# A change to a kernel

A Trainium2 kernel in raw Bass. Each change is traced through the code before it is run; then its result is given, and at the end why.

## The inputs

From the reference program:

~~~python
kernel_name = 'mk_decoder_postln_d1_seqx_r8_07e46f'
~~~

The reference program's inputs, by name, type and shape:

~~~text
x: float32 [4, 256, 256]
ctx_1024: float32 [4, 256, 128]
L0_attn_w_qkv: float32 [6144, 256]
L0_attn_w_o: float32 [256, 2048]
L0_xattn_Wq: float32 [128, 128]
L0_xattn_bq: float32 [128]
L0_xattn_Wk: float32 [128, 128]
L0_xattn_bk: float32 [128]
L0_ffn_weight: float32 [256, 256]
L0_ffn_gate_w: float32 [8, 256]
L0_ffn_A_w: float32 [8, 16, 256]
L0_ffn_B_w: float32 [8, 256, 16]
~~~

## The kernel

This version passes the check below. Parts that the changes do not touch are left out, as marked.

~~~python
from contextlib import ExitStack
import concourse.bass as bass
from concourse import mybir
F32 = mybir.dt.float32
F32R = mybir.dt.float32r
ALU = mybir.AluOpType
ACT = mybir.ActivationFunctionType
AX = mybir.AxisListType
P = 128
BATCH, SEQ, DM = 4, 256, 256
HEADS, HD, WINDOW = 16, 128, 64
CTX = 128
EXPERTS, RANK = 8, 16
LORA_ALPHA = 16.0
EPS = 1e-5
SCALE = float(HD) ** -0.5
TOK = BATCH * SEQ
KT = DM // P
TILES = TOK // P
GROUPS = HEADS // 2
SLOTS = 4
HALVES = BATCH // 2
PASS = GROUPS * 2 // SLOTS
UNITS = HALVES * PASS * SLOTS
LAST_IT = HALVES * PASS - 1
PAIR = 2 * SEQ
S0 = SEQ // 2
S1 = SEQ - WINDOW
SW = S0 + S1
FW = DM + EXPERTS + EXPERTS * RANK
PIECE = 512
QK_H0, QK_H1, WV, WO = range(4)
WARM_UP = 13
LOADED = 16
def build(nc, x_nat, x_T, ctx_T, w_qk, w_v, w_o, cross_wT, ffn_T, lora_bT,
          rope_cos, rope_sin, score_mask, identity, below, out):
    ctx = ExitStack()
    with ctx:
        def sb(name, shape, dt=F32):
            return ctx.enter_context(nc.sbuf_tensor(name, shape, dt))
        def bank(name):
            return ctx.enter_context(nc.psum_tensor(name, [P, 512], F32))
        def sem(name):
            return ctx.enter_context(nc.semaphore(name))
        x_hi = sb("x_hi", [P, KT, TOK], F32R)
        x_lo = sb("x_lo", [P, KT, TOK], F32R)
        acc = sb("acc", [P, TILES, DM])
        stage = sb("stage", [P, 4, PIECE])
        ff_sb = sb("ff_sb", [P, 2, 2, FW])
        lora = sb("lora", [P, 2, 2, PAIR // 2])
        qk_hi = sb("qk_hi", [P, 2, 2, KT, HD], F32R)
        qk_lo = sb("qk_lo", [P, 2, 2, KT, HD], F32R)
        v_hi = sb("v_hi", [P, KT, HEADS * HD], F32R)
        v_lo = sb("v_lo", [P, KT, HEADS * HD], F32R)
# ... lines 55 to 66 left out
        mix_T = sb("mix_T", [P, BATCH, 2, SEQ])
        cosT = sb("cosT", [P, PAIR])
        sinT = sb("sinT", [P, PAIR])
        mask = sb("mask", [P, SW])
        ident = sb("ident", [P, P])
        cross_w = sb("cross_w", [P, 2 * CTX + 2])
        xq_w, xk_w, xbias = cross_w[:, 0:CTX], cross_w[:, CTX:2 * CTX], cross_w[:, 2 * CTX:]
        ffn_w = sb("ffn_w", [P, KT, FW])
        lora_b = sb("lora_b", [P, DM])
        tri = sb("tri", [P, EXPERTS * EXPERTS])
        nmin = sb("nmin", [P, 2, 2])
        carrier = sb("carrier", [1, 2 * SLOTS])
        rsum = sb("rsum", [P, 2, 2])
        rinv = sb("rinv", [P, 2, 2])
        xmax = sb("xmax", [P, BATCH, 2])
        xsum = sb("xsum", [P, BATCH, 2])
        xinv = sb("xinv", [P, BATCH, 2])
        stats = sb("stats", [P, TILES, 6])
        moments = sb("moments", [P, 3, TILES, 2])
        veps = sb("veps", [P, 3, TILES])
        rstd = sb("rstd", [P, 3, TILES])
        power = sb("power", [P, 2])
        nlmax = sb("nlmax", [P, TILES])
        lexp = sb("lexp", [P, TILES, EXPERTS])
        before = sb("before", [P, TILES, EXPERTS, 2, EXPERTS])
        rank = sb("rank", [P, TILES * EXPERTS])
        chosen = sb("chosen", [P, TILES, EXPERTS])
        gsum = sb("gsum", [P, TILES])
        ginv = sb("ginv", [P, TILES])
        x_first = rope[:, 0:2, :]
        x_second = energy[:, 0:2, :, :].rearrange("p a b n -> p a (b n)")
        ctx_sb = kr[:, :, :].rearrange("p a n -> p (a n)")
        flat_vals = vals[:, :, :, :, :].rearrange("p a b c n -> p (a b c n)")
        xq_sb, xk_sb = flat_vals[:, 0:TOK], flat_vals[:, TOK:2 * TOK]
        def x1_T(part):
            i, n = part
            return energy[:, i // 2 % 2, :, i % 2 * P:(i % 2 + n) * P]
        def x2_T(part):
            i, n = part
            return energy[:, 2 + i // 2 % 2, :, i % 2 * P:(i % 2 + n) * P]
        def ff(part):
            i, n = part
            return ff_sb[:, i // 2 % 2, i % 2:i % 2 + n, :]
        def lora_t(part):
            i, n = part
            return lora[:, 0, i // 2 % 2, i % 2 * P:(i % 2 + n) * P].rearrange("p (m n) -> p m n", n=P)
        def lora_tT(part):
            i, n = part
            return lora[:, 1, i // 2 % 2, i % 2 * P:(i % 2 + n) * P]
        def rows(part):
            i, n = part
            return acc[:, i:i + n, :]
        def residual_in_bank(part):
            return part[0] >= 4
        def end(part):
            return part[0] + part[1]
# ... lines 123 to 127 left out
        last_banks_T = [bank_t[0], bank_t[1], bank_t[0], bank_t[1]]
        bank_y = dict(zip(range(4, TILES), last_banks))
        bank_x1T = {0: bank_t[1], 2: bank_t[1]} | dict(zip(range(4, TILES), last_banks_T))
        bank_xm = {0: bank_q, 2: bank_q} | bank_y
        bank_x2T = {0: bank_t[0], 2: bank_k} | dict(zip(range(4, TILES), last_banks_T))
        bank_ff = {0: bank_s, 2: [bank_q, bank_k]} | {i: [bank_x2T[i]] for i in range(4, TILES)}
        bank_lT = {0: bank_t[0], 2: bank_k} | dict(zip(range(4, TILES), last_banks_T))
        bank_f = {0: bank_q, 2: bank_q} | bank_y
        ctx_in = [sem(f"ctx_in{i}") for i in range(2)]
        xT_in, tab_in, ffn_in = (sem(n) for n in ("xT_in", "tab_in", "ffn_in"))
        piece_in = [sem(f"piece_in{i}") for i in range(4)]
        hi_done = [sem(f"hi_done{i}") for i in range(4)]
        lo_done = [sem(f"lo_done{i}") for i in range(4)]
        xhi_done, x_split = sem("xhi_done"), sem("x_split")
        xT2_in = sem("xT2_in")
        zeroed = sem("zeroed")
        xproj_ready, xproj_copied = sem("xproj_ready"), sem("xproj_copied")
        energy_ready, xmax_done, xexp_done, xinv_done, energy_done = (
            sem(n) for n in ("energy_ready", "xmax_done", "xexp_done", "xinv_done", "energy_done"))
        mix_ready, mix_copied = sem("mix_ready"), sem("mix_copied")
        q_ready, k_ready, v_ready, v_copied = (sem(n) for n in ("q_ready", "k_ready", "v_ready", "v_copied"))
        q_scaled, k_scaled, q_rotated, k_rotated = (
            sem(n) for n in ("q_scaled", "k_scaled", "q_rotated", "k_rotated"))
        scores_ready, masked_done, exp_done, rinv_done, probs_done = (
            sem(n) for n in ("scores_ready", "masked_done", "exp_done", "rinv_done", "probs_done"))
        t_ready, t_copied, o_ready = sem("t_ready"), sem("t_copied"), sem("o_ready")
        head_hi_done, head_done = sem("head_hi_done"), sem("head_done")
        last_y_ready = sem("last_y_ready")
        y_ready, y_added = sem("y_ready"), sem("y_added")
        ln_moments = [sem(f"ln_moments{i}") for i in range(3)]
        ln_stats, ln_veps = sem("ln_stats"), sem("ln_veps")
        ln_rstd = [sem(f"ln_rstd{i}") for i in range(3)]
        x1_done, x1T_ready, x1T_copied = sem("x1_done"), sem("x1T_ready"), sem("x1T_copied")
        xm_ready, x2_summed, x2_done, x2T_ready, x2T_copied = (
            sem(n) for n in ("xm_ready", "x2_summed", "x2_done", "x2T_ready", "x2T_copied"))
        ff_ready, ff_copied, base_done, lmax_done, lexp_done, gate_step, lora_done = (
            sem(n) for n in ("ff_ready", "ff_copied", "base_done", "lmax_done", "lexp_done", "gate_step",
                             "lora_done"))
        lT_ready, lT_copied, f_ready, x3_summed, x3_done = (
            sem(n) for n in ("lT_ready", "lT_copied", "f_ready", "x3_summed", "x3_done"))
        out_done = sem("out_done")
        loop_half = [0]
        def back(it, slot, n):
            turns, slot = divmod(slot - n, SLOTS)
            return (it + turns if turns else it), slot
        def present(it, slot, n):
            return not isinstance(it, int) or 0 <= SLOTS * it + slot - n < UNITS
        def first(it):
            return isinstance(it, int) and it == 0
        def half_of(it):
            return it // PASS if isinstance(it, int) else loop_half[0]
        def group_of(it, slot):
            return it * 2 + (slot // 2 - GROUPS * half_of(it))
        def wait(eng, semaphore, it, slot, each, plus):
            value = it * (each * SLOTS) + (each * slot + plus)
            if not isinstance(value, int) or value > 0:
                eng.wait_ge(semaphore, value)
        def wait_piece(eng, semaphore, it, slot, each=1):
            eng.wait_ge(semaphore, it * (2 * each) + each * (slot // 2 + 1))
        def all_steps(eng, step):
            for slot in range(SLOTS):
                step(0, slot)
            loop_half[0] = 0
            with eng.Fori(1, PASS) as it:
                for slot in range(SLOTS):
                    step(it, slot)
            for slot in range(SLOTS):
                step(PASS, slot)
            loop_half[0] = 1
            with eng.Fori(PASS + 1, 2 * PASS - 1) as it:
                for slot in range(SLOTS):
                    step(it, slot)
            for slot in range(SLOTS):
                step(LAST_IT, slot)
        B0, B1 = (0, 2), (2, 2)
        T4, T5, T6, T7 = ((i, 1) for i in range(4, TILES))
        def first_of_second_half(it, slot):
            return isinstance(it, int) and it == PASS and slot == 0
        def last(it, slot, n):
            return isinstance(it, int) and it == LAST_IT and slot == n
        def staged(piece):
            if piece == WV:
                return stage[:, piece, :].rearrange("p (k n) -> p k n", k=KT)
            return stage[:, piece, :]
        def weight_part(piece, it, slot, part):
            if piece == WV:
                return (v_hi, v_lo)[part][:, :, bass.ds(group_of(it, slot) * (2 * HD), 2 * HD)]
            if piece == WO:
                return (o_hi, o_lo)[part][:, bass.ds(group_of(it, slot) * (2 * DM), 2 * DM)]
            return (qk_hi, qk_lo)[part][:, piece, :, :, :].rearrange("p a k n -> p (a k n)")
        block = ctx.enter_context(nc.Block())
        @block.sync
        def _(sp):
            def load(piece, n, g):
                src = (w_qk[g, :, 0:PIECE], w_qk[g, :, PIECE:2 * PIECE], w_v[g, :, :], w_o[g, :, :])[piece]
                if not isinstance(n, int) or n:
                    sp.wait_ge(lo_done[piece], n)
                sp.dma_start(stage[:, piece, :], src).then_inc(piece_in[piece], 16)
            sp.dma_start(ctx_sb[:, 0:PAIR], ctx_T[:, 0:PAIR]).then_inc(ctx_in[0], 16)
            sp.dma_start(cross_w[:, :], cross_wT).then_inc(ctx_in[0], 16)
            sp.dma_start(ctx_sb[:, PAIR:2 * PAIR], ctx_T[:, PAIR:2 * PAIR]).then_inc(ctx_in[1], 16)
            sp.dma_start(x_first, x_T[:, :, 0:PAIR]).then_inc(xT_in, 16)
            load(QK_H0, 0, 0)
            sp.dma_start(cosT[:, :], rope_cos).then_inc(tab_in, 16)
            sp.dma_start(sinT[:, :], rope_sin).then_inc(tab_in, 16)
            load(QK_H1, 0, 0)
            load(WV, 0, 0)
            sp.dma_start(mask[:, :], score_mask).then_inc(tab_in, 16)
            sp.dma_start(ident[:, :], identity).then_inc(tab_in, 16)
            load(WO, 0, 0)
            sp.dma_start(acc[:, :, :], x_nat).then_inc(y_added, LOADED)
            sp.dma_start(ffn_w[:, :, :], ffn_T).then_inc(ffn_in, 16)
            sp.dma_start(lora_b[:, :], lora_bT).then_inc(ffn_in, 16)
            sp.dma_start(tri[:, :], below).then_inc(ffn_in, 16)
            load(QK_H0, 1, 1)
            load(QK_H1, 1, 1)
            load(WV, 1, 1)
            sp.wait_ge(mix_ready, BATCH)
            sp.dma_start(x_second, x_T[:, :, PAIR:2 * PAIR]).then_inc(xT2_in, 16)
            load(QK_H0, 2, 2)
            load(WO, 1, 1)
            with sp.Fori(2, GROUPS - 1) as n:
                load(QK_H1, n, n)
                load(WV, n, n)
                load(QK_H0, n + 1, n + 1)
                load(WO, n, n)
            load(QK_H1, GROUPS - 1, GROUPS - 1)
            load(WV, GROUPS - 1, GROUPS - 1)
            load(QK_H0, GROUPS, 0)
            load(WO, GROUPS - 1, GROUPS - 1)
            with sp.Fori(0, GROUPS - 1) as g:
                load(QK_H1, g + GROUPS, g)
                load(QK_H0, g + (GROUPS + 1), g + 1)
            load(QK_H1, 2 * GROUPS - 1, GROUPS - 1)
            for part in (B0, B1, T4, T5, T6, T7):
                sp.wait_ge(x3_done, end(part))
                sp.dma_start(out[:, part[0]:end(part), :], rows(part)).then_inc(out_done, 16)
            sp.wait_ge(out_done, 16 * 6)
        @block.tensor
        def _(pe):
            def three_passes(dst, w, x, first, last):
                for n, (a, b) in enumerate(((0, 0), (0, 1), (1, 0))):
                    mm = pe.matmul(dst, w[a], x[b], start=first and n == 0, stop=last and n == 2)
                return mm
            def project(dst, what, it, slot):
                pair, j = half_of(it), slot % 2
                for k in range(KT):
                    mm = three_passes(dst[:, :], (qk_hi[:, j, what, k, :], qk_lo[:, j, what, k, :]),
                                      (x_hi[:, k, pair * PAIR:(pair + 1) * PAIR],
                                       x_lo[:, k, pair * PAIR:(pair + 1) * PAIR]), k == 0, k == KT - 1)
                return mm
            def q_project(it, slot):
                wait_piece(pe, lo_done[slot % 2], it, slot)
                wait(pe, q_scaled, it, slot, 1, 0)
                project(bank_q, 0, it, slot).then_inc(q_ready, 1)
            def k_project(it, slot):
                wait(pe, k_scaled, it, slot, 1, 0)
                project(bank_k, 1, it, slot).then_inc(k_ready, 1)
            def v_project(it, slot):
                if half_of(it) == 0:
                    wait_piece(pe, lo_done[WV], it, slot)
                if first(it):
                    wait(pe, v_copied, it, slot, 1, 0)
                else:
                    wait(pe, y_added, it, slot, 1, LOADED - 3)
                for m in range(2):
# ... lines 294 to 300 left out
            def scores(it, slot):
                wait(pe, q_rotated, it, slot, 1, 1)
                wait(pe, k_rotated, it, slot, 1, 1)
                q, k = qr[:, slot % 2, :], kr[:, slot % 2, :]
                for b in range(2):
                    wait(pe, masked_done, it, slot, 2, b - 1)
                    o = b * SEQ
                    pe.matmul(bank_s[b][:, 0:S0], q[:, o:o + P], k[:, o:o + P], start=True, stop=True)
                    pe.matmul(bank_s[b][:, S0:SW], q[:, o + P:o + SEQ], k[:, o + WINDOW:o + SEQ],
                              start=True, stop=True).then_inc(scores_ready, 1)
            def transposes(it, slot):
                for b in range(2):
                    wait(pe, probs_done, it, slot, 2, b + 1)
                    wait(pe, t_copied, it, slot, 2, b - 1)
                    t, p = bank_t[b], probs[:, b, :]
                    pe.transpose(t[:, 0:P], p[:, 0:P], ident[:, :])
                    pe.transpose(t[:, P:P + WINDOW], p[0:WINDOW, P:2 * P], ident[0:WINDOW, 0:WINDOW])
                    pe.transpose(t[:, P + WINDOW:SW], p[:, 2 * P:3 * P], ident[:, :]).then_inc(t_ready, 1)
# ... lines 319 to 330 left out
            def add_residual(part, bank, stop):
                return pe.matmul(bank[:, 0:DM], ident[:, :], acc[:, part[0], :], start=False, stop=stop)
            def last_out_project(part):
                i = part[0]
                pe.wait_ge(head_done, UNITS)
                c = (i - 4) * P
                for j in range(2):
                    o = ((GROUPS - 1) * 2 + j) * DM
                    mm = three_passes(bank_y[i][:, 0:DM],
                                      (head_hi[:, 2 + j, c:c + P], head_lo[:, 2 + j, c:c + P]),
                                      [w[:, o:o + DM] for w in (o_hi, o_lo)], j == 0, False)
                pe.wait_ge(y_added, LOADED + UNITS - 5 + i // 2)
                add_residual(part, bank_y[i], True).then_inc(last_y_ready, 1)
            def out_project(it, slot):
                pair, b = divmod(slot, 2)
# ... lines 346 to 348 left out
                if present(it, slot, -3):
                    wait(pe, v_copied, *back(it, slot, -3), 1, 1)
                else:
                    wait(pe, y_added, it, slot, 1, LOADED)
                for m in range(2):
# ... lines 354 to 360 left out
            def step(it, slot):
                if last(it, slot, 2):
                    pe.wait_ge(x2_summed, end(B0))
                if first_of_second_half(it, slot):
                    pe.wait_ge(x_split, 2)
                q_project(it, slot)
                k_project(it, slot)
                if last(it, slot, 1):
                    x1_transposes(B0)
                if last(it, slot, 3):
                    x1_transposes(B1)
                    lora_transposes(B0)
                if last(it, slot, 2):
                    x2_transposes(B0)
                if first(it) and slot == 0:
                    cross_energy()
# ... lines 377 to 380 left out
                if last(it, slot, 2):
                    pe.wait_ge(masked_done, 2 * (UNITS - 3))
                    feed_forward(B0)
                if last(it, slot, 1):
                    pe.wait_ge(x1T_copied, end(B0))
                if last(it, slot, 3):
                    pe.wait_ge(x1T_copied, end(B1))
                    pe.wait_ge(lT_copied, end(B0))
                if present(it, slot, 2):
                    transposes(*back(it, slot, 2))
                if first(it) and slot == 1:
                    pe.wait_ge(mix_copied, BATCH)
                if last(it, slot, 1):
                    pe.wait_ge(q_scaled, UNITS - 2)
                    cross_mix(B0)
                if last(it, slot, 2):
                    pe.wait_ge(ff_copied, end(B0))
                if last(it, slot, 3):
                    pe.wait_ge(q_scaled, UNITS)
                    lora_add(B0)
                if present(it, slot, 1):
                    scores(*back(it, slot, 1))
# ... lines 403 to 406 left out
            def cross_project():
                for n in range(4):
                    pe.wait_ge(ctx_in[n // 2], (32, 16)[n // 2])
                    w, o = (xq_w, xk_w)[n % 2], (n // 2) * PAIR
                    pe.matmul(proj_bank[n][:, :], w[:, :], ctx_sb[:, o:o + PAIR],
                              start=True, stop=True).then_inc(xproj_ready, 1)
            def cross_energy():
                pe.wait_ge(xproj_copied, 4)
                for b in range(BATCH):
                    for m in range(2):
                        o = b * SEQ
                        mm = pe.matmul(proj_bank[b][:, m * SEQ:(m + 1) * SEQ],
                                       xq_sb[:, o + m * P:o + (m + 1) * P], xk_sb[:, o:o + SEQ],
                                       start=True, stop=True)
                    mm.then_inc(energy_ready, 1)
            def cross_transposes():
                pe.wait_ge(tab_in, 64)
                for b in range(BATCH):
                    pe.wait_ge(energy_done, b + 1)
                    for k in range(2):
                        for m in range(2):
                            c = k * SEQ + m * P
                            mm = pe.transpose(proj_bank[b][:, c:c + P], energy[:, b, m, k * P:(k + 1) * P],
                                              ident[:, :])
                    mm.then_inc(mix_ready, 1)
            def transpose_part(part, dst):
                i, n = part
                for k in range(KT):
                    for m in range(n):
                        c = (k * n + m) * P
                        mm = pe.transpose(dst[:, c:c + P], acc[:, i + m, k * P:(k + 1) * P], ident[:, :])
                return mm
            def x1_transposes(part):
                pe.wait_ge(x1_done, end(part))
                transpose_part(part, bank_x1T[part[0]]).then_inc(x1T_ready, part[1])
            def cross_mix(part):
# ... lines 443 to 452 left out
            def x2_transposes(part):
                pe.wait_ge(x2_done, end(part))
                transpose_part(part, bank_x2T[part[0]]).then_inc(x2T_ready, part[1])
# ... lines 456 to 465 left out
            def last_gates(part):
                pe.wait_ge(x2T_copied, end(part))
                for k in range(KT):
                    mm = pe.matmul(bank_x2T[part[0]][:, DM:FW], x2_T(part)[:, k, :], ffn_w[:, k, DM:FW],
                                   start=(k == 0), stop=(k == KT - 1))
                mm.then_inc(ff_ready, 1)
            def last_dense(part):
                for k in range(KT):
                    pe.matmul(bank_f[part[0]][:, 0:DM], x2_T(part)[:, k, :], ffn_w[:, k, 0:DM],
                              start=(k == 0), stop=False)
                add_residual(part, bank_f[part[0]], False)
            def lora_transposes(part):
                i, n = part
                pe.wait_ge(lora_done, end(part))
                for m in range(n):
                    mm = pe.transpose(bank_lT[i][:, m * P:(m + 1) * P], lora_t(part)[:, m, :], ident[:, :])
                mm.then_inc(lT_ready, n)
            def lora_add(part):
                i, n = part
                pe.wait_ge(lT_copied, end(part))
                for m in range(n):
                    mm = pe.matmul(bank_f[i][:, m * DM:(m + 1) * DM], lora_tT(part)[:, m * P:(m + 1) * P],
                                   lora_b[:, :], start=not residual_in_bank(part), stop=True)
                mm.then_inc(f_ready, n)
# ... lines 490 to 497 left out
            transposes(LAST_IT, 2)
            pe.wait_ge(x3_summed, end(B0))
            cross_mix(B1)
            v_project(LAST_IT, 3)
# ... lines 502 to 529 left out
            last_gates(T5)
            pe.wait_ge(ff_copied, end(T4))
            x2_transposes(T6)
            last_dense(T5)
            pe.wait_ge(ff_copied, end(T5))
            x2_transposes(T7)
            last_gates(T6)
            last_dense(T6)
            pe.wait_ge(ff_copied, end(T6))
            lora_transposes(T4)
            last_gates(T7)
            lora_add(T4)
            last_dense(T7)
            pe.wait_ge(ff_copied, end(T7))
            lora_transposes(T5)
            lora_add(T5)
# ... lines 546 to 550 left out
        def _(dve):
            def q_scale(it, slot):
                rotate(it, slot, q_ready, q_rotated, bank_q, 0).then_inc(q_scaled, 1)
            def k_scale(it, slot):
                rotate(it, slot, k_ready, k_rotated, bank_k, 2).then_inc(k_scaled, 1)
            def rotate(it, slot, ready, rotated, src, n):
                wait(dve, ready, it, slot, 1, 1)
                wait(dve, rotated, it, slot, 1, 0)
                h = HD // 2
                dve.tensor_tensor(rope[:, n, :], src[:, :], cosT[:, :], ALU.mult)
                dve.tensor_tensor(rope[0:h, n + 1, :], src[h:HD, :], sinT[h:HD, :], ALU.mult)
                return dve.tensor_tensor(rope[h:HD, n + 1, :], src[0:h, :], sinT[0:h, :], ALU.mult)
            def mask_and_max(it, slot):
                for b in range(2):
                    wait(dve, scores_ready, it, slot, 2, b + 1)
                    wait(dve, exp_done, it, slot, 2, b - 1)
                    dve.memset(carrier[0:1, 2 * slot + b:2 * slot + b + 1], 0.0)
                    for t, (a, z) in enumerate(((0, S0), (S0, SW))):
                        last = dve.tensor_tensor_reduce(masked[:, b, a:z], bank_s[b][:, a:z], mask[:, a:z],
                                                        -SCALE, 3e38, ALU.add, ALU.min, nmin[:, b, t:t + 1])
                    last.then_inc(masked_done, 1)
            def normalise(it, slot):
                for b in range(2):
                    wait(dve, exp_done, it, slot, 2, b + 1)
                    dve.reciprocal(rinv[:, b, :], rsum[:, b, :]).then_inc(rinv_done, 1)
                    wait(dve, rinv_done, it, slot, 2, b + 1)
                    dve.tensor_scalar(probs[:, b, 0:S0], probs[:, b, 0:S0], rinv[:, b, 0:1], None, ALU.mult)
                    dve.tensor_scalar(probs[:, b, P + WINDOW:], probs[:, b, P + WINDOW:], rinv[:, b, 1:2],
                                      None, ALU.mult).then_inc(probs_done, 1)
            def head_low(it, slot):
                wait(dve, head_hi_done, it, slot, 1, 1)
                dve.tensor_tensor(head_lo[:, slot, :], bank_o[:, :], head_hi[:, slot, :].bitcast(F32),
                                  ALU.subtract).then_inc(head_done, 1)
            def add_output(it, slot):
                wait(dve, y_ready, it, slot, 1, 1)
                wait(dve, y_added, it, slot, 1, LOADED)
                sums = rows((4 * half_of(it) + 2 * (slot % 2), 2)).rearrange("p m n -> p (m n)")
                dve.tensor_tensor(sums, bank_vy[:, :], sums, ALU.add).then_inc(y_added, 1)
            def cross_max(b):
                dve.wait_ge(energy_ready, b + 1)
                dve.tensor_reduce(xmax[:, b, :], proj_bank[b][:, :].rearrange("p (m n) -> p m n", m=2),
                                  AX.X, ALU.max, negate=True).then_inc(xmax_done, 1)
            def cross_normalise(b):
                dve.wait_ge(xexp_done, b + 1)
                dve.reciprocal(xinv[:, b, :], xsum[:, b, :]).then_inc(xinv_done, 1)
                dve.wait_ge(xinv_done, b + 1)
                for m in range(2):
                    last = dve.tensor_scalar(energy[:, b, m, :], energy[:, b, m, :], xinv[:, b, m:m + 1],
                                             None, ALU.mult)
                last.then_inc(energy_done, 1)
            def split_x_first():
                dve.wait_ge(xT_in, 16)
                dve.tensor_copy(x_hi[:, :, 0:PAIR], x_first).then_inc(xhi_done, 1)
                dve.wait_ge(xhi_done, 1)
                dve.tensor_tensor(x_lo[:, :, 0:PAIR], x_first, x_hi[:, :, 0:PAIR].bitcast(F32),
                                  ALU.subtract).then_inc(x_split, 1)
            def step(it, slot):
# ... lines 608 to 616 left out
                if last(it, slot, 0):
                    norm_sums(0, B0)
                    norm_sums(0, B1)
                if last(it, slot, 1):
                    ln2_sums(B0)
                if last(it, slot, 2):
                    gating(B0)
                if last(it, slot, 3):
                    ln3_sums(B0)
                if present(it, slot, 1):
                    normalise(*back(it, slot, 1))
                if last(it, slot, 0):
                    norm_apply(0, B0, x1_done)
                if last(it, slot, 1):
                    norm_apply(1, B0, x2_done)
                if present(it, slot, 4):
                    add_output(*back(it, slot, 4))
                if present(it, slot, 2):
                    head_low(*back(it, slot, 2))
                if last(it, slot, 1):
                    norm_apply(0, B1, x1_done)
                if last(it, slot, 3):
                    norm_apply(2, B0, x3_done)
            counted = 0
            def summed(part, m):
                return bank_y[m][:, 0:DM] if residual_in_bank(part) else acc[:, m, :]
            def norm_sums(norm, part):
                nonlocal counted
                i, n = part
                for m in range(i, i + n):
                    dve.bn_stats(stats[:, m, :], summed(part, m)).then_inc(ln_stats, 1)
                counted += n
                dve.wait_ge(ln_stats, counted)
                for m in range(i, i + n):
                    last = dve.bn_aggr(moments[:, norm, m, :], stats[:, m, :])
                last.then_inc(ln_moments[norm], n)
            def norm_apply(norm, part, done):
                dve.wait_ge(ln_rstd[norm], end(part))
                for m in range(part[0], end(part)):
                    dve.tensor_scalar(acc[:, m, :], summed(part, m), moments[:, norm, m, 0:1],
                                      rstd[:, norm, m:m + 1], ALU.subtract, ALU.mult).then_inc(done, 1)
            def last_sums(norm, part, ready, value):
                dve.wait_ge(ready, value)
                norm_sums(norm, part)
            def ln2_sums(part):
                i, n = part
                dve.wait_ge(x1_done, end(part))
                dve.wait_ge(xm_ready, end(part))
                dve.tensor_tensor(rows(part), bank_xm[i][:, 0:n * DM].rearrange("p (m n) -> p m n", m=n),
                                  rows(part), ALU.add).then_inc(x2_summed, n)
                dve.wait_ge(x2_summed, end(part))
                norm_sums(1, part)
            gates = 0
            def counted_gate(instruction):
                nonlocal gates
                gates += 1
                instruction.then_inc(gate_step, 1)
                return gates
            def gating(part):
                (i, n), e8, z = part, EXPERTS, end(part)
                f = ff(part)
                logit = f[:, :, DM:DM + e8]
                dve.wait_ge(ff_copied, z)
                dve.tensor_reduce(nlmax[:, i:z], logit, AX.X, ALU.max, negate=True).then_inc(lmax_done, n)
                for t in range(i, z):
                    other = logit[:, t - i, :].unsqueeze(1).to_broadcast([P, e8, e8])
                    mine = logit[:, t - i, :].unsqueeze(2).to_broadcast([P, e8, e8])
                    larger, equal = before[:, t, :, 0, :], before[:, t, :, 1, :]
                    compared = counted_gate(dve.tensor_tensor(equal, other, mine, ALU.is_equal))
                    dve.tensor_tensor(larger, other, mine, ALU.is_gt)
                    dve.wait_ge(gate_step, compared)
                    made = counted_gate(dve.tensor_tensor(
                        equal, equal, tri[:, :].rearrange("p (e f) -> p e f", f=e8), ALU.mult))
                dve.wait_ge(gate_step, made)
                made = counted_gate(dve.tensor_reduce(
                    rank[:, i * e8:z * e8], before[:, i:z, :, :, :].rearrange("p m e t f -> p (m e) (t f)"),
                    AX.X, ALU.add))
                dve.wait_ge(lexp_done, z)
                dve.wait_ge(gate_step, made)
                for t in range(i, z):
                    made = counted_gate(dve.scalar_tensor_tensor(
                        chosen[:, t, :], rank[:, t * e8:(t + 1) * e8], 1.5, lexp[:, t, :], ALU.is_lt, ALU.mult,
                        accum_out=gsum[:, t:t + 1]))
                dve.wait_ge(gate_step, made)
                made = counted_gate(dve.reciprocal(ginv[:, i:z], gsum[:, i:z]))
                dve.wait_ge(gate_step, made)
                for t in range(i, z):
                    dve.scalar_tensor_tensor(lora_t(part)[:, t - i, :].rearrange("p (e r) -> p e r", e=e8),
                                             f[:, t - i, DM + e8:FW].rearrange("p (e r) -> p e r", e=e8),
                                             ginv[:, t:t + 1],
                                             chosen[:, t, :].unsqueeze(2).to_broadcast([P, e8, RANK]),
                                             ALU.mult, ALU.mult).then_inc(lora_done, 1)
            def ln3_sums(part):
                i, n = part
                dve.wait_ge(base_done, end(part))
                dve.wait_ge(f_ready, end(part))
                dve.tensor_tensor(rows(part), bank_f[i][:, 0:n * DM].rearrange("p (m n) -> p m n", m=n),
                                  rows(part), ALU.add).then_inc(x3_summed, n)
                dve.wait_ge(x3_summed, end(part))
                norm_sums(2, part)
            for b in range(2):
                dve.memset(probs[:, b, P:P + WINDOW], 0.0).then_inc(zeroed, 1)
            dve.memset(power[:, :], -0.5).then_inc(zeroed, 1)
            split_x_first()
            dve.wait_ge(x_split, 1)
            dve.wait_ge(tab_in, 64)
            all_steps(dve, step)
            mask_and_max(LAST_IT, 3)
            normalise(LAST_IT, 3)
            ln2_sums(B1)
            head_low(LAST_IT, 2)
            norm_apply(1, B1, x2_done)
            add_output(LAST_IT, 0)
            head_low(LAST_IT, 3)
            add_output(LAST_IT, 1)
            last_sums(0, T4, last_y_ready, 1)
            last_sums(0, T5, last_y_ready, 2)
            norm_apply(0, T4, x1_done)
            last_sums(0, T6, last_y_ready, 3)
            norm_apply(0, T5, x1_done)
            last_sums(0, T7, last_y_ready, 4)
            norm_apply(0, T6, x1_done)
            norm_apply(0, T7, x1_done)
            last_sums(1, T4, xm_ready, end(T4))
            gating(B1)
            norm_apply(1, T4, x2_done)
            last_sums(1, T5, xm_ready, end(T5))
            last_sums(1, T6, xm_ready, end(T6))
            norm_apply(1, T5, x2_done)
            last_sums(1, T7, xm_ready, end(T7))
            norm_apply(1, T6, x2_done)
            norm_apply(1, T7, x2_done)
            gating(T4)
            ln3_sums(B1)
            gating(T5)
            norm_apply(2, B1, x3_done)
            last_sums(2, T4, f_ready, end(T4))
            gating(T6)
            norm_apply(2, T4, x3_done)
            last_sums(2, T5, f_ready, end(T5))
            gating(T7)
            norm_apply(2, T5, x3_done)
            last_sums(2, T6, f_ready, end(T6))
            last_sums(2, T7, f_ready, end(T7))
            norm_apply(2, T6, x3_done)
            norm_apply(2, T7, x3_done)
        @block.scalar
        def _(act):
            def weight_high(piece, it, slot):
                wait_piece(act, piece_in[piece], it, slot, 16)
                if piece in (QK_H0, QK_H1):
                    wait(act, k_ready, it, slot, 1, -1)
                act.activation(weight_part(piece, it, slot, 0), staged(piece), ACT.Copy).then_inc(hi_done[piece], 1)
            def copy_probs(it, slot):
                for b in range(2):
                    wait(act, t_ready, it, slot, 2, b + 1)
                    wait(act, o_ready, it, slot, 2, b - 1)
                    act.activation(probs_T[:, b, :], bank_t[b][:, 0:SW], ACT.Copy).then_inc(t_copied, 1)
            def head_high(it, slot):
                wait(act, o_ready, it, slot, 2, 2)
                if not first(it):
                    wait(act, y_added, it, 2 * (slot // 2), 1, LOADED - 2)
                act.activation(head_hi[:, slot, :], bank_o[:, :], ACT.Copy).then_inc(head_hi_done, 1)
            def exps(it, slot):
                for b in range(2):
                    wait(act, masked_done, it, slot, 2, b + 1)
                    wait(act, t_ready, it, slot, 2, b - 1)
                    act.activation(probs[:, b, 0:S0], masked[:, b, 0:S0], ACT.Exp, bias=nmin[:, b, 0:1],
                                   scale=-1.0, accum_out=rsum[:, b, 0:1])
                    act.activation(probs[:, b, P + WINDOW:], masked[:, b, S0:SW], ACT.Exp, bias=nmin[:, b, 1:2],
                                   scale=-1.0, accum_out=rsum[:, b, 1:2]).then_inc(exp_done, 1)
            def copy_values(it, slot):
                pair, b = divmod(slot, 2)
                wait(act, v_ready, it, slot, 1, 1)
                wait(act, o_ready, it, 2 * pair, 2, -4)
                act.activation(vals[:, pair, b, :, :].rearrange("p m n -> p (m n)"), bank_vy[:, :],
                               ACT.Copy).then_inc(v_copied, 1)
            def step(it, slot):
# ... lines 795 to 799 left out
                if last(it, slot, 1):
                    copy_x1T(B0)
                if last(it, slot, 3):
                    copy_x1T(B1)
                    copy_loraT(B0)
                if last(it, slot, 2):
                    copy_x2T(B0)
                if first(it) and slot == 2:
                    act.wait_ge(xT2_in, 16)
# ... lines 809 to 815 left out
                if last(it, slot, 2):
                    copy_ff(B0)
                if present(it, slot, 2):
                    copy_probs(*back(it, slot, 2))
                if present(it, slot, 1):
                    exps(*back(it, slot, 1))
                if last(it, slot, 2):
                    gate_exps(B0)
                if present(it, slot, 2):
                    head_high(*back(it, slot, 2))
            def cross_exps():
                for b in range(BATCH):
                    act.wait_ge(xmax_done, b + 1)
                    for m in range(2):
                        last = act.activation(energy[:, b, m, :], proj_bank[b][:, m * SEQ:(m + 1) * SEQ], ACT.Exp,
                                              bias=xmax[:, b, m:m + 1], accum_out=xsum[:, b, m:m + 1])
                    last.then_inc(xexp_done, 1)
            def copy_mix():
                for b in range(BATCH):
                    act.wait_ge(mix_ready, b + 1)
                    act.activation(mix_T[:, b, :, :].rearrange("p k n -> p (k n)"), proj_bank[b][:, :],
                                   ACT.Copy).then_inc(mix_copied, 1)
            def add_bias(n):
                act.wait_ge(xproj_ready, n + 1)
                act.wait_ge(ctx_in[0], 32)
                dst, o = (xq_sb, xk_sb)[n % 2], (n // 2) * PAIR
                act.activation(dst[:, o:o + PAIR], proj_bank[n][:, :], ACT.Identity,
                               bias=xbias[:, n % 2:n % 2 + 1]).then_inc(xproj_copied, 1)
            def copy_T(src, dst, part, copied):
                n = part[1] * P
                act.activation(dst, src[:, 0:KT * n].rearrange("p (k n) -> p k n", k=KT),
                               ACT.Copy).then_inc(copied, part[1])
            def copy_x1T(part):
                act.wait_ge(x1T_ready, end(part))
                copy_T(bank_x1T[part[0]], x1_T(part), part, x1T_copied)
            def copy_x2T(part):
                act.wait_ge(x2T_ready, end(part))
                copy_T(bank_x2T[part[0]], x2_T(part), part, x2T_copied)
            def copy_ff(part):
                o = DM if residual_in_bank(part) else 0
                for m in range(part[1]):
                    act.wait_ge(ff_ready, part[0] + m + 1)
                    act.activation(ff(part)[:, m, o:FW], bank_ff[part[0]][m][:, o:FW],
                                   ACT.Copy).then_inc(ff_copied, 1)
            def gate_exps(part):
                act.wait_ge(lmax_done, end(part))
                for m in range(part[1]):
                    i = part[0] + m
                    act.activation(lexp[:, i, :], ff(part)[:, m, DM:DM + EXPERTS], ACT.Exp,
                                   bias=nlmax[:, i:i + 1]).then_inc(lexp_done, 1)
            def copy_loraT(part):
                act.wait_ge(lT_ready, end(part))
                act.activation(lora_tT(part), bank_lT[part[0]][:, 0:part[1] * P],
                               ACT.Copy, scale=LORA_ALPHA).then_inc(lT_copied, part[1])
            add_bias(0)
            weight_high(QK_H0, 0, 0)
            for n in (1, 2, 3):
                add_bias(n)
            act.wait_ge(zeroed, 3)
            all_steps(act, step)
            copy_probs(LAST_IT, 2)
            exps(LAST_IT, 3)
            copy_values(LAST_IT, 3)
            head_high(LAST_IT, 2)
            copy_probs(LAST_IT, 3)
            head_high(LAST_IT, 3)
            copy_x2T(B1)
            copy_x1T(T4)
            copy_x1T(T5)
            copy_ff(B1)
            copy_x1T(T6)
            copy_x1T(T7)
            gate_exps(B1)
            copy_loraT(B1)
            copy_x2T(T4)
            copy_x2T(T5)
            copy_ff(T4)
            copy_ff(T5)
            copy_x2T(T6)
            gate_exps(T4)
            copy_x2T(T7)
            copy_ff(T6)
            copy_loraT(T4)
            gate_exps(T5)
            copy_ff(T7)
            copy_loraT(T5)
            gate_exps(T6)
            copy_loraT(T6)
            gate_exps(T7)
            copy_loraT(T7)
        @block.gpsimd
        def _(pool):
            def weight_low(piece, it, slot):
                wait_piece(pool, hi_done[piece], it, slot)
                pool.tensor_tensor(weight_part(piece, it, slot, 1), staged(piece),
                                   weight_part(piece, it, slot, 0).bitcast(F32),
                                   ALU.subtract).then_inc(lo_done[piece], 1)
            def rotate(it, slot, scaled, n, dst, rotated):
                wait(pool, scaled, it, slot, 1, 1)
                wait(pool, scores_ready, it, slot, 2, -2)
                pool.tensor_tensor(dst[:, slot % 2, :], rope[:, n, :], rope[:, n + 1, :],
                                   ALU.add).then_inc(rotated, 1)
            def step(it, slot):
                if present(it, slot, -1):
                    ahead = back(it, slot, -1)
                    weight_low(ahead[1] % 2, *ahead)
                if half_of(it) == 0:
                    weight_low((WV, WO)[slot % 2], it, slot)
                rotate(it, slot, q_scaled, 0, qr, q_rotated)
                rotate(it, slot, k_scaled, 2, kr, k_rotated)
                if first(it) and slot == 2:
                    pool.wait_ge(xhi_done, 2)
                    pool.tensor_tensor(x_lo[:, :, PAIR:2 * PAIR], x_second,
                                       x_hi[:, :, PAIR:2 * PAIR].bitcast(F32), ALU.subtract).then_inc(x_split, 1)
                if last(it, slot, 0):
                    inverse_std(0, B0)
                    inverse_std(0, B1)
                if last(it, slot, 1):
                    inverse_std(1, B0)
                if last(it, slot, 2):
                    add_dense(B0)
                if last(it, slot, 3):
                    inverse_std(2, B0)
            count = 0
            def inverse_std(norm, part):
                nonlocal count
                i, z = part[0], end(part)
                pool.wait_ge(ln_moments[norm], z)
                pool.tensor_scalar(veps[:, norm, i:z], moments[:, norm, i:z, 1], EPS, None,
                                   ALU.add).then_inc(ln_veps, 1)
                count += 1
                pool.wait_ge(ln_veps, count)
                pool.tensor_tensor(rstd[:, norm, i:z], veps[:, norm, i:z], power[:, 0:z - i],
                                   ALU.pow).then_inc(ln_rstd[norm], z - i)
            def add_dense(part):
                pool.wait_ge(ff_copied, end(part))
                pool.tensor_tensor(rows(part), rows(part), ff(part)[:, :, 0:DM],
                                   ALU.add).then_inc(base_done, part[1])
            pool.wait_ge(zeroed, 3)
            weight_low(QK_H0, 0, 0)
            all_steps(pool, step)
            inverse_std(1, B1)
            for part in (T4, T5, T6, T7):
                inverse_std(0, part)
            inverse_std(1, T4)
            add_dense(B1)
            for part in (T5, T6, T7):
                inverse_std(1, part)
            inverse_std(2, B1)
            for part in (T4, T5, T6, T7):
                inverse_std(2, part)
def kernel(**inputs):
    import numpy as np
    import concourse.bacc as bacc
    from concourse.bass_utils import run_bass_kernel_spmd
    f32 = np.float32
    a = {k: np.asarray(v) for k, v in inputs.items()}
    x = a["x"].reshape(TOK, DM)
    wqkv, inner = a["L0_attn_w_qkv"], HEADS * HD
    qk = wqkv[:2 * inner].reshape(2, GROUPS, 2, HD, KT, P)
    v = wqkv[2 * inner:].reshape(GROUPS, 2 * HD, KT, P)
    o = a["L0_attn_w_o"].reshape(DM, GROUPS, 2, HD)
    lay = {
        "x_nat": x.reshape(TILES, P, DM).transpose(1, 0, 2),
        "x_T": x.reshape(TOK, KT, P).transpose(2, 1, 0),
        "ctx_T": a["ctx_1024"].reshape(TOK, CTX).T,
        "w_qk": qk.transpose(1, 5, 2, 0, 4, 3).reshape(GROUPS, P, 2 * PIECE),
        "w_v": v.transpose(0, 3, 2, 1).reshape(GROUPS, P, PIECE),
        "w_o": o.transpose(1, 3, 2, 0).reshape(GROUPS, P, PIECE),
        "cross_wT": np.concatenate([a["L0_xattn_Wq"].T, a["L0_xattn_Wk"].T,
                                    np.stack([a["L0_xattn_bq"], a["L0_xattn_bk"]], axis=1)], axis=1),
        "ffn_T": np.concatenate([a["L0_ffn_weight"], a["L0_ffn_gate_w"],
                                 a["L0_ffn_A_w"].reshape(EXPERTS * RANK, DM)], axis=0)
                   .reshape(FW, KT, P).transpose(2, 1, 0),
        "lora_bT": a["L0_ffn_B_w"].transpose(0, 2, 1).reshape(EXPERTS * RANK, DM),
    }
    half = HD // 2
    inv_freq = (f32(1.0) / f32(10000.0) ** (np.arange(0, HD, 2, dtype=f32) / f32(HD))).astype(f32)
    angle = inv_freq[:, None] * np.arange(SEQ, dtype=f32)[None, :]
    cos, sin = np.cos(angle).astype(f32), np.sin(angle).astype(f32)
    query = np.arange(P)[:, None]
    key0, key1 = np.arange(S0)[None, :], np.arange(WINDOW, SEQ)[None, :]
    seen = np.concatenate([(key0 <= query) & (key0 > query - WINDOW),
                           (key1 <= query + P) & (key1 > query + P - WINDOW)], axis=1)
    expert = np.arange(EXPERTS)
    lay |= {
        "rope_cos": np.tile(np.concatenate([cos, cos]), (1, 2)),
        "rope_sin": np.tile(np.concatenate([sin, -sin]), (1, 2)),
        "score_mask": np.where(seen, f32(0), f32(-1e30)),
        "identity": np.eye(P, dtype=f32),
        "below": np.tile((expert[None, :] < expert[:, None]).astype(f32).reshape(1, -1), (P, 1)),
    }
    nc = bacc.Bacc("TRN2", target_bir_lowering=False, num_devices=1)
    arrays, args = {}, []
    for name, value in lay.items():
        arrays[name + "_dram"] = np.ascontiguousarray(value)
        args.append(nc.dram_tensor(name + "_dram", value.shape, F32, kind="ExternalInput").ap())
    args.append(nc.dram_tensor("out_dram", (P, TILES, DM), F32, kind="ExternalOutput").ap())
    build(nc, *args)
    r = run_bass_kernel_spmd(nc, [arrays], core_ids=[0])
    got = r.results[0]["out_dram"]
    return np.ascontiguousarray(got.transpose(1, 0, 2)).reshape(BATCH, SEQ, DM)
~~~

## The check

Each version is built for the chip and then run in the instruction-level simulator with its race detector on. The run must end, and the outputs must be finite and agree with the reference within bounds. A version can fail by a data race, a semaphore race, a deadlock, NaN or inf, wrong values, a read of memory that it has not written, or a refusal by the build. The simulator fills memory that was never written with NaN and refuses most reads of bytes that still belong to an earlier tile.

## Change 1, to the kernel above

~~~diff
--- before.py
+++ after.py
@@ -30,7 +30,7 @@
 FW = DM + EXPERTS + EXPERTS * RANK
 PIECE = 512
 QK_H0, QK_H1, WV, WO = range(4)
-WARM_UP = 13
+WARM_UP = 15
 LOADED = 16
 def build(nc, x_nat, x_T, ctx_T, w_qk, w_v, w_o, cross_wT, ffn_T, lora_bT,
           rope_cos, rope_sin, score_mask, identity, below, out):
@@ -85,6 +85,7 @@
         moments = sb("moments", [P, 3, TILES, 2])
         veps = sb("veps", [P, 3, TILES])
         rstd = sb("rstd", [P, 3, TILES])
+        nshift = sb("nshift", [P, 3, TILES])
         power = sb("power", [P, 2])
         nlmax = sb("nlmax", [P, TILES])
         lexp = sb("lexp", [P, TILES, EXPERTS])
@@ -160,6 +161,7 @@
         x1_done, x1T_ready, x1T_copied = sem("x1_done"), sem("x1T_ready"), sem("x1T_copied")
         xm_ready, x2_summed, x2_done, x2T_ready, x2T_copied = (
             sem(n) for n in ("xm_ready", "x2_summed", "x2_done", "x2T_ready", "x2T_copied"))
+        shift_done, x3_done_act = sem("shift_done"), sem("x3_done_act")
         ff_ready, ff_copied, base_done, lmax_done, lexp_done, gate_step, lora_done = (
             sem(n) for n in ("ff_ready", "ff_copied", "base_done", "lmax_done", "lexp_done", "gate_step",
                              "lora_done"))
@@ -259,8 +261,9 @@
                 load(QK_H1, g + GROUPS, g)
                 load(QK_H0, g + (GROUPS + 1), g + 1)
             load(QK_H1, 2 * GROUPS - 1, GROUPS - 1)
-            for part in (B0, B1, T4, T5, T6, T7):
-                sp.wait_ge(x3_done, end(part))
+            for part, done, count in ((B0, x3_done, 2), (B1, x3_done_act, 2), (T4, x3_done_act, 3),
+                                      (T5, x3_done_act, 4), (T6, x3_done_act, 5), (T7, x3_done, 3)):
+                sp.wait_ge(done, count)
                 sp.dma_start(out[:, part[0]:end(part), :], rows(part)).then_inc(out_done, 16)
             sp.wait_ge(out_done, 16 * 6)
         @block.tensor
@@ -731,12 +734,8 @@
             add_output(LAST_IT, 1)
             last_sums(0, T4, last_y_ready, 1)
             last_sums(0, T5, last_y_ready, 2)
-            norm_apply(0, T4, x1_done)
             last_sums(0, T6, last_y_ready, 3)
-            norm_apply(0, T5, x1_done)
             last_sums(0, T7, last_y_ready, 4)
-            norm_apply(0, T6, x1_done)
-            norm_apply(0, T7, x1_done)
             last_sums(1, T4, xm_ready, end(T4))
             gating(B1)
             norm_apply(1, T4, x2_done)
@@ -749,16 +748,12 @@
             gating(T4)
             ln3_sums(B1)
             gating(T5)
-            norm_apply(2, B1, x3_done)
             last_sums(2, T4, f_ready, end(T4))
             gating(T6)
-            norm_apply(2, T4, x3_done)
             last_sums(2, T5, f_ready, end(T5))
             gating(T7)
-            norm_apply(2, T5, x3_done)
             last_sums(2, T6, f_ready, end(T6))
             last_sums(2, T7, f_ready, end(T7))
-            norm_apply(2, T6, x3_done)
             norm_apply(2, T7, x3_done)
         @block.scalar
         def _(act):
@@ -841,6 +836,15 @@
                 dst, o = (xq_sb, xk_sb)[n % 2], (n // 2) * PAIR
                 act.activation(dst[:, o:o + PAIR], proj_bank[n][:, :], ACT.Identity,
                                bias=xbias[:, n % 2:n % 2 + 1]).then_inc(xproj_copied, 1)
+            shifts = 0
+            def norm_apply(norm, part, done):
+                nonlocal shifts
+                shifts += part[1]
+                act.wait_ge(shift_done, shifts)
+                for m in range(part[0], end(part)):
+                    src = bank_y[m][:, 0:DM] if residual_in_bank(part) else acc[:, m, :]
+                    act.activation(acc[:, m, :], src, ACT.Identity, bias=nshift[:, norm, m:m + 1],
+                                   scale=rstd[:, norm, m:m + 1]).then_inc(done, 1)
             def copy_T(src, dst, part, copied):
                 n = part[1] * P
                 act.activation(dst, src[:, 0:KT * n].rearrange("p (k n) -> p k n", k=KT),
@@ -880,12 +884,16 @@
             copy_probs(LAST_IT, 3)
             head_high(LAST_IT, 3)
             copy_x2T(B1)
+            norm_apply(0, T4, x1_done)
             copy_x1T(T4)
+            norm_apply(0, T5, x1_done)
             copy_x1T(T5)
             copy_ff(B1)
+            norm_apply(0, T6, x1_done)
             copy_x1T(T6)
+            gate_exps(B1)
+            norm_apply(0, T7, x1_done)
             copy_x1T(T7)
-            gate_exps(B1)
             copy_loraT(B1)
             copy_x2T(T4)
             copy_x2T(T5)
@@ -900,9 +908,13 @@
             copy_ff(T7)
             copy_loraT(T5)
             gate_exps(T6)
+            norm_apply(2, B1, x3_done_act)
             copy_loraT(T6)
             gate_exps(T7)
+            norm_apply(2, T4, x3_done_act)
             copy_loraT(T7)
+            norm_apply(2, T5, x3_done_act)
+            norm_apply(2, T6, x3_done_act)
         @block.gpsimd
         def _(pool):
             def weight_low(piece, it, slot):
@@ -947,6 +959,11 @@
                 pool.wait_ge(ln_veps, count)
                 pool.tensor_tensor(rstd[:, norm, i:z], veps[:, norm, i:z], power[:, 0:z - i],
                                    ALU.pow).then_inc(ln_rstd[norm], z - i)
+            def shift(norm, part):
+                pool.wait_ge(ln_rstd[norm], end(part))
+                for m in range(part[0], end(part)):
+                    pool.tensor_scalar(nshift[:, norm, m:m + 1], moments[:, norm, m, 0:1], rstd[:, norm, m:m + 1],
+                                       -1.0, ALU.mult, ALU.mult).then_inc(shift_done, 1)
             def add_dense(part):
                 pool.wait_ge(ff_copied, end(part))
                 pool.tensor_tensor(rows(part), rows(part), ff(part)[:, :, 0:DM],
@@ -955,15 +972,26 @@
             weight_low(QK_H0, 0, 0)
             all_steps(pool, step)
             inverse_std(1, B1)
+            inverse_std(0, T4)
+            shift(0, T4)
+            inverse_std(0, T5)
+            shift(0, T5)
+            inverse_std(0, T6)
+            shift(0, T6)
+            inverse_std(0, T7)
+            shift(0, T7)
+            add_dense(B1)
             for part in (T4, T5, T6, T7):
-                inverse_std(0, part)
-            inverse_std(1, T4)
-            add_dense(B1)
-            for part in (T5, T6, T7):
                 inverse_std(1, part)
             inverse_std(2, B1)
-            for part in (T4, T5, T6, T7):
-                inverse_std(2, part)
+            shift(2, B1)
+            inverse_std(2, T4)
+            shift(2, T4)
+            inverse_std(2, T5)
+            shift(2, T5)
+            inverse_std(2, T6)
+            shift(2, T6)
+            inverse_std(2, T7)
 def kernel(**inputs):
     import numpy as np
     import concourse.bacc as bacc
~~~

### Trace

1. The diff, hunk by hunk.
- `WARM_UP` goes from 13 to 15; its use is in lines left out.
- `nshift` is a new SBUF tensor, [P, 3, 8] fp32, 96 bytes per partition.
- Two semaphores are new: `shift_done`, `x3_done_act`.
- The SP output loop waits on `x3_done` or `x3_done_act` with literal counts.
- DVE drops `norm_apply(0, T4..T7)` and `norm_apply(2, B1, T4, T5, T6)`; `norm_apply(2, T7)` stays.
- ACT gains `norm_apply`, reading `bank_y[m]` or `acc`, `nshift` and `rstd`, and writing `acc`.
- The ACT tail gains eight calls, and `gate_exps(B1)` moves ahead of `copy_x1T(T7)`.
- Pool gains `shift`.
- The Pool tail interleaves shifts and puts `add_dense(B1)` before `inverse_std(1, T4)`.

2. The arithmetic. The old form is `(x - mean) * rstd`. The new form is `rstd * x + nshift`, with nshift = `moments * rstd * -1.0`. The results agree up to rounding. The Trainium skill, on ScalarE activation LUTs, gives `func(scale * in + bias)` with either operand as a per-partition pointer, so both [P, 1] slices are legal. `ACT.Identity` is already used by `add_bias`. Pool touches only SBUF in `shift`. The ACT source for T4 to T7 is fp32 PSUM, and the destination is SBUF.

3. First writes of `nshift`. Does ACT read a column before Pool writes it? Pool increments `shift_done` once per tile: T4 1, T5 2, T6 3, T7 4, then B1 5 and 6, T4 7, T5 8, T6 9. ACT waits `shifts`: T4 1, T5 2, T6 3, T7 4, B1 6, T4 7, T5 8, T6 9. The calls come in the same order on both sides, and norm 2 of T7 has neither a shift nor an ACT call. Each ACT read sits behind its own column.

4. Pool's own read after write. `shift` waits `ln_rstd[norm] >= end(part)`. For norm 0 the B0 and B1 calls give 4, so T4 makes 5 and T7 makes 8. For norm 2, B0 gives 2, B1 4, T4 5, T5 6, T6 7, T7 8. The `moments` columns are covered by `ln_moments` in `inverse_std`. The waits are met by the immediately preceding `inverse_std`.

5. Two engines now increment `x1_done`. Could an ACT increment stand in for a DVE one at `x1_done >= 4`? DVE gives 2 for B0 and 2 for B1. `ln2_sums(B1)` runs `dve.wait_ge(x1_done, end(part))` with 4 on DVE, before `last_sums(0, T4, ...)`. The first ACT increment follows `shift_done` 1, which follows `ln_moments[0]` 5, which follows that wait. The values 5 to 8 therefore come only from ACT, in order.

6. The output loop. `x3_done` receives 2 from B0 and 1 from T7 on DVE: waits 2 and 3. `x3_done_act` receives B1 2, T4 3, T5 4, T6 5, and the loop waits for exactly these. Six DMAs still make 96 on `out_done`.

7. PSUM and `acc` for norm 0 of T4. ACT reads `bank_y[4]` and writes `acc[:, 4, :]`. Is the DVE read of that bank finished? `norm_sums` waits `ln_stats`, then `bn_aggr` raises `ln_moments[0]`, then Pool, then ACT. PE read `acc[:, 4, :]` in `add_residual` before `last_y_ready` 1, which DVE awaited. `bank_xm[4]` is this same bank, and PE's `x1_transposes(T4)` waits `x1_done` 5, now raised after the ACT read. The body and placement of `cross_mix(T4)` are left out, but it consumes the copied transpose and so sits behind that wait. DVE rewrites `acc[:, 4, :]` in `norm_apply(1, T4)` only after `xm_ready` 5. The list `last_banks` is in lines left out. `bank_y` is unchanged by the diff.

8. Norm 2. For B1, DVE's `ln3_sums` writes rows 2 and 3 and reads them for statistics. Pool then shifts, and ACT rewrites in place. No later DVE call touches those rows. For T4, `f_ready` 5 follows PE's residual read of `acc[:, 4, :]` in `last_dense`. DVE awaits 5, and ACT follows through moments and shift. T5 and T6 repeat this with 6 and 7. The DMA reads follow `x3_done_act`, so the output rows are settled.

9. Pool order. Does `add_dense(B1)` before `inverse_std(1, T4)` close a cycle? It waits `ff_copied` 4. ACT raises that in `copy_ff(B1)`, behind norm 0 of T4 and T5 and their copies. Those need shifts issued on Pool before `add_dense`. Neither needs norm 1 of T4. DVE's `gating(B1)` precedes `norm_apply(1, T4)` and also needs `ff_copied` 4. Shifts for T6 and T7 need only `last_sums(0, ...)`. Nothing in this move waits on itself.

10. The `gate_exps(B1)` move is the sharper case. It waits `lmax_done` 4 from `gating(B1)`, which stands behind `last_sums(1, T4, xm_ready, 5)`, hence behind PE's mix of T4. Only after it does ACT raise `x1_done` to 8. If PE ran `x1_transposes(T7)` before the mix of T4, the loop would close. That PE order is within lines 502 to 529, which are left out. The printed data need of the T4 mix is its own tile: `x1_T` holds [P, KT, n*P] for one part, and the B0 mix waits `x1T_copied` only for B0. T7 shares `bank_t[1]` with T5, so its transpose must also follow a copy. The printed later phase staggers `x2_transposes(T7)` behind work on earlier tiles. No printed line forces the cycle.

11. The rest of the ACT tail. `norm_apply(2, B1)` follows `gate_exps(T6)`. That needs `gating(T6)`, behind `f_ready` 5, which rests on `copy_loraT(T4)` earlier on ACT. `gate_exps(T7)` rests on `f_ready` 6 and `copy_loraT(T5)`, also earlier. Norm 2 of T4 needs a DVE sum issued before `gating(T6)`. Norm 2 of T6 needs `f_ready` 7, and `copy_loraT(T6)` precedes it. DVE's `norm_apply(2, T7)` awaits `ln_rstd[2]` 8, from Pool's last line. These are acyclic.

12. Reused buffers after the reorder. `copy_ff(T6)` writes columns DM:FW of the slot whose 0:DM `add_dense(B1)` reads, so the bytes are disjoint. The `ff(B1)` gate columns are read by `gating(B1)`, which precedes `norm_apply(1, T6)` on DVE, and that feeds the T6 chain. `WARM_UP` can only be seen as a count here.

13. Weighing. No printed line yields a race, a miscount or a stale read. The riskiest new access is ACT's read of `bank_y[m]` with `nshift`, closed by `act.wait_ge(shift_done, shifts)`. The remaining risk is a hang through the unseen PE order around `x1_transposes(T7)`. The forecast is that the version passes.

Verdict before the run: it passes the check (chance of passing: 84 in 100).

### Result

The version passed the check.

## Why change 1 passed

A near version failed with a semaphore race:

~~~text
SemaphoreRace: DVE (I-3154) increments semaphore 179:x3_done from 7 to 8 and is not ordered after SP (I-155)'s wait for it >= 6, which can be met by Activation (I-3903) (incremented it to 6) and also by this update: on hardware the wait may pass after either.
~~~

From that version to this one (the hunks that bear on the fault; 3 others are left out):

~~~diff
--- before.py
+++ after.py
@@ -162,5 +162,5 @@
         xm_ready, x2_summed, x2_done, x2T_ready, x2T_copied = (
             sem(n) for n in ("xm_ready", "x2_summed", "x2_done", "x2T_ready", "x2T_copied"))
-        shift_done = sem("shift_done")
+        shift_done, x3_done_act = sem("shift_done"), sem("x3_done_act")
         ff_ready, ff_copied, base_done, lmax_done, lexp_done, gate_step, lora_done = (
             sem(n) for n in ("ff_ready", "ff_copied", "base_done", "lmax_done", "lexp_done", "gate_step",
@@ -262,6 +262,7 @@
                 load(QK_H0, g + (GROUPS + 1), g + 1)
             load(QK_H1, 2 * GROUPS - 1, GROUPS - 1)
-            for part in (B0, B1, T4, T5, T6, T7):
-                sp.wait_ge(x3_done, end(part))
+            for part, done, count in ((B0, x3_done, 2), (B1, x3_done_act, 2), (T4, x3_done_act, 3),
+                                      (T5, x3_done_act, 4), (T6, x3_done_act, 5), (T7, x3_done, 3)):
+                sp.wait_ge(done, count)
                 sp.dma_start(out[:, part[0]:end(part), :], rows(part)).then_inc(out_done, 16)
             sp.wait_ge(out_done, 16 * 6)
@@ -908,11 +909,11 @@
             copy_loraT(T5)
             gate_exps(T6)
-            norm_apply(2, B1, x3_done)
+            norm_apply(2, B1, x3_done_act)
             copy_loraT(T6)
             gate_exps(T7)
-            norm_apply(2, T4, x3_done)
+            norm_apply(2, T4, x3_done_act)
             copy_loraT(T7)
-            norm_apply(2, T5, x3_done)
-            norm_apply(2, T6, x3_done)
+            norm_apply(2, T5, x3_done_act)
+            norm_apply(2, T6, x3_done_act)
         @block.gpsimd
         def _(pool):
~~~

The easiest place to break is the output loop. Rows are finished by two engines: DVE normalises B0 and T7, while ACT normalises B1, T4, T5 and T6.

The near version counted both on `x3_done` with `sp.wait_ge(x3_done, end(part))`. DVE's `norm_apply(2, T7, x3_done)` waits for `ln_rstd[2]` 8, which needs nothing from ACT's `norm_apply(2, T5, ...)` or `norm_apply(2, T6, ...)`; it does need `f_ready` 8 and so `copy_loraT(T7)`, which ACT runs after norm 2 of B1 and T4. With B0 and B1 at 4 and T4 at 5, the T7 increment could make 6 while ACT had not finished T5. SP would then send T5's rows early. The message names exactly this pair: SP's wait for 6 against the DVE increment "from 7 to 8".

Here `x3_done_act` carries only ACT's increments (waits 2, 3, 4, 5) and `x3_done` only DVE's (waits 2 and 3). Each wait therefore has one possible last increment. The rule behind the message: a wait must not be satisfiable by a different increment that is ordered neither after the wait nor after the increments the wait counts. Before the change DVE made every `x3_done` increment, in its own order.

`x1_done` still has two engines but is sound. DVE's `ln2_sums(B1)` waits for 4 before the T4 statistics, and ACT's first increment depends on those through `ln_moments[0]`, `ln_rstd[0]` and `shift_done`.

On a chip. No chip run of this version is shown, and a pass in the simulator leaves that open.

The trace in hindsight. The forecast was right. Step 6 decided it by assigning "2 from B0 and 1 from T7 on DVE" to `x3_done` and the rest to `x3_done_act`. It recounted values but never asked what a shared count would allow, which is the hazard the near version ran into. Step 5 asked that question for `x1_done` and closed it properly.

Step 10 rested on left-out PE lines and ended with "No printed line forces the cycle". The pass settles that doubt: the moved `gate_exps(B1)` does not deadlock. Step 7 left `cross_mix` and `last_banks` open and step 12 left `WARM_UP` open. The check found no fault there.

To carry over. When part of a sequence of increments on one semaphore moves to another engine, check for every wait value whether the other engine's later increment could fill the count. Either give each engine its own semaphore and recount, or find the dependency that orders the other engine's increment after the wait or after the increments the wait counts.
